# A change to a kernel

A Trainium2 kernel in raw Bass for eight cores. Each change is traced through the code before it is run; then its result is given, and at the end why.

## The inputs

From the reference program:

~~~python
kernel_name = 'mk_conv_preact_d2_conv_nhwc256_80073b'
_drawn_inputs = setup_inputs
def setup_inputs(seed: int = 0):
    np.random.seed(seed)
    _w = jnp.asarray
    def _rec_inputs():
        import jax
        import jax.numpy as jnp
        _gk = jax.random.key(seed)
        x = -0.000125 + 0.9999 * jax.random.normal(jax.random.fold_in(_gk, 1), (8, 128, 128, 256), jnp.float32)
        return x
    x = _rec_inputs()
    def _L0_conv_setup():
        import jax, jax.numpy as jnp
        import numpy as np
        B, H, W, C = (8, 128, 128, 256)
        key = jax.random.key(seed)
        k1, k2 = jax.random.split(key)
        x = jax.random.normal(k1, (B, H, W, C), dtype=jnp.float32)
        gamma = jax.random.normal(k2, (), dtype=jnp.float32)
        return {'x': x, 'gamma': gamma}
    _L0_conv_all = _L0_conv_setup()
    _L0_conv_in = {k: v for k, v in _L0_conv_all.items() if k in ('gamma', )}
    del _L0_conv_all
    def _L1_conv_setup():
        import jax, jax.numpy as jnp
        import numpy as np
        B, H, W, C = (32, 64, 64, 256)
        CROP = 48
        ITER_N = 5
        def _conv2d_same(y, w, b):
            out = jax.lax.conv_general_dilated(y, w, window_strides=(1, 1), padding='SAME', dimension_numbers=('NHWC', 'HWIO', 'NHWC'))
            return out + b
        key = jax.random.key(seed)
        k0, k1, k2 = jax.random.split(key, 3)
        x = jax.random.normal(k0, (B, H, W, C), dtype=jnp.float32)
        w1 = jax.random.normal(k1, (3, 3, C, C), dtype=jnp.float32) * 0.02
        b1 = jnp.zeros((C,), dtype=jnp.float32)
        w2 = jax.random.normal(k2, (3, 3, C, C), dtype=jnp.float32) * 0.02
        b2 = jnp.zeros((C,), dtype=jnp.float32)
        return {'x': x, 'w1': w1, 'b1': b1, 'w2': w2, 'b2': b2}
    _L1_conv_all = _L1_conv_setup()
    _L1_conv_in = {k: v for k, v in _L1_conv_all.items() if k in ('w1', 'b1', 'w2', 'b2', )}
    del _L1_conv_all
    return {
        "x": x,
        "L0_conv_gamma": _L0_conv_in["gamma"],
        "L1_conv_w1": _L1_conv_in["w1"],
        "L1_conv_b1": _L1_conv_in["b1"],
        "L1_conv_w2": _L1_conv_in["w2"],
        "L1_conv_b2": _L1_conv_in["b2"],
    }
def setup_inputs(seed=0):
    import zlib
    import numpy as np
    out = dict(_drawn_inputs(seed))
    spreads = {'L1_conv_b1': (0.0, 0.8), 'L1_conv_b2': (0.0, 0.3)}
    factors = {'L1_conv_w1': 200.0, 'L1_conv_w2': 8.0}
    for name, (base, spread) in spreads.items():
        noise = np.random.default_rng([zlib.crc32(name.encode()), seed]).standard_normal(out[name].shape)
        drawn = base * np.exp(spread * noise) if base else spread * noise
        out[name] = jnp.asarray(drawn.astype(out[name].dtype))
    for name, factor in factors.items():
        out[name] = (out[name] * factor).astype(out[name].dtype)
    return out
~~~

## The kernel

This version passes the check below. Parts that the changes do not touch are left out, as marked.

~~~python
import concourse.bass as bass
from concourse import mybir
from contextlib import ExitStack
f32 = mybir.dt.float32
f16 = mybir.dt.float16
ALU = mybir.AluOpType
ACT = mybir.ActivationFunctionType
AX = mybir.AxisListType
CORES = 8
H, W_, C = 128, 128, 256
N = H * W_
P = 128
KB = C // P
GN = C // 32
NG = C // GN
EPS = 1e-5
CROP = 48
CR0 = (H - CROP) // 2
M = CROP * CROP
NJ = M // C
MAXNEG = -3.0e38
NT = W_
CT = 8
AG = 4
GROUPS = NT // AG
HL = 4
KEEP = 8
CROP_CHUNKS = list(range(CR0 // CT, (CR0 + CROP) // CT))
OTHER_CHUNKS = [c for c in range(NT // CT) if c not in CROP_CHUNKS]
CHUNK_ORDER = OTHER_CHUNKS + CROP_CHUNKS
GROUP_ORDER = [c * (CT // AG) + i for c in CHUNK_ORDER for i in range(CT // AG)]
ALONE = (0, 1, 2, 3, GROUPS - 2, GROUPS - 1)
LOADS = [(GROUP_ORDER[g] * AG, AG if g in ALONE else CT) for g in range(GROUPS) if g in ALONE or g % 2 == 0]
LOAD_OF = [sum(i in ALONE or i % 2 == 0 for i in range(g + 1)) - 1 for g in range(GROUPS)]
KEPT = range(GROUPS - HL - KEEP, GROUPS - HL)
RING_PAIRS = [GROUP_ORDER[g] * (AG // 2) + i for g in range(GROUPS - HL, GROUPS) for i in range(AG // 2)]
OTHER_PAIRS = [c * (CT // 2) + i for c in OTHER_CHUNKS for i in range(CT // 2)]
CROP_PAIRS = [c * (CT // 2) + i for c in CROP_CHUNKS for i in range(CT // 2)]
T_PAIRS, STAGED_PAIRS = OTHER_PAIRS[:4], OTHER_PAIRS[4:]
STAGES = 4
DVE_SUMS = tuple(range(1, 30, 2))
PE_SUMS = tuple(g for g in range(GROUPS) if g not in DVE_SUMS)
FOLD_AFTER = GROUPS - 1
QUADRANT = 32
UNIT_ROWS = 9
UNITS = [(r, min(UNIT_ROWS, CROP - r)) for r in range(0, CROP, UNIT_ROWS)]
CROPMM = [(u, m) for u in range(len(UNITS)) for m in range(KB)]
CB = 3
HEADS_ACT = (0, 2, 4, 6, 8, 10)
TP_BANKS = ("TP0", "TP1")
GRAM_BANKS, CROP_BANKS, COV_BANKS = TP_BANKS + ("G0", "G1"), TP_BANKS + ("MAT",), TP_BANKS + ("ROW",)
MAX_BANKS = GRAM_BANKS + ("COL",)
ROOT_BANKS = TP_BANKS + ("ROW", "MAT")
CHAIN = [("asm", "RRRRRR", GRAM_BANKS), ("rank", "RRTT", MAX_BANKS), ("max", "TT", MAX_BANKS), ("sw", "E", TP_BANKS),
         ("crop1", "S", ()), ("crop3", "SE", CROP_BANKS), ("crop5", "S", ()), ("crop6", "E", CROP_BANKS), ("crop8", "S", ()),
         ("crop9", "E", CROP_BANKS), ("covs", "S" * 7, ()), ("cov", "E", TP_BANKS), ("casm", "EEE", COV_BANKS), ("norm", "SS", ROOT_BANKS)]
CHAIN += [(f"n{i}", "SSE" if i % 2 else "SSSE", ROOT_BANKS) for i in range(6)] + [(f"v{i}", "SSE", ROOT_BANKS) for i in range(4)]
CHAIN += [("w1", "EE", ROOT_BANKS), ("w2", "EE", ROOT_BANKS), ("gate", "EE", ROOT_BANKS)]
def steps_of(chain):
    n, plan, kinds = 0, {}, {"R": 0, "T": 0, "E": 0, "S": 0}
    for stage, kinds_here, _ in chain:
        plan[stage] = []
        for kind in kinds_here:
            plan[stage].append((n, kind, kinds[kind]))
            n, kinds[kind] = n + 1, kinds[kind] + 1
    assert [kinds[k] for k in "RTS"] == [len(RING_PAIRS), len(T_PAIRS), len(STAGED_PAIRS)], kinds
    return plan, kinds["E"]
STEPS, EARLY = steps_of(CHAIN)
ALL_STEPS = [step for stage, *_ in CHAIN for step in STEPS[stage]]
def banks_of(chain):
    used, bank_of, before = {}, [], []
    for stage, _, banks in chain:
        for n, kind, _ in STEPS[stage]:
            if kind == "S":
                bank_of.append(None)
                before.append(None)
                continue
            bank = min(banks, key=lambda b: used.get(b, -1))
            bank_of.append(bank)
            before.append(used.get(bank))
            used[bank] = n
    return bank_of, before
BANK_OF, BANK_BEFORE = banks_of(CHAIN)
LAST_R, LAST_T = (max(i for stage in ("asm", "rank", "max") for _, k, i in STEPS[stage] if k == kind) for kind in "RT")
EARLY_PAIRS = (T_PAIRS + CROP_PAIRS)[:EARLY]
LATE_PAIRS = (T_PAIRS + CROP_PAIRS)[EARLY:] + STAGED_PAIRS
WARM_UP = 24
OBANKS = 6
DVE_EARLY = 12
POOL_EARLY = EARLY - DVE_EARLY
LATE_STORES = [2] * ((len(LATE_PAIRS) - 2) // 2) + [1, 1]
def filling(**steps):
    def fill(stage):
        for n, kind, i in STEPS[stage]:
            if kind in steps:
                steps[kind](n, i)
    return fill
def build(nc, x, gamma, w1, b1, w2, b2, out):
# ... lines 99 to 102 left out
    with ctx:
        def sb(name, shape, dt=f32):
            return ctx.enter_context(nc.sbuf_tensor(name, shape, dt))
        def sem(name):
            return ctx.enter_context(nc.semaphore(name))
# ... lines 108 to 112 left out
        stage = kept[:, 0:STAGES * AG * 2 * C].rearrange("p (s q t c) -> p s q t c", s=STAGES, q=AG // 2, t=2)
        taken = [STAGES * AG * C]
        def over(n):
            words = kept[:, :].bitcast(f32)[:, taken[0]:taken[0] + n]
            taken[0] += n
            assert taken[0] <= KEEP * AG * C
            return words
        ghl = parts[:, :].rearrange("p (k j a c) -> p k j a c", k=KB, j=NJ, a=2)
        accp, accd = sb("accp", [P, AG * C]), sb("accd", [P, AG * C])
        e0, e1 = sb("e0", [P, 2 * C]), sb("e1", [P, 3 * P])
        dgm = sb("dgm", [P, KB, 2, P])
        ident, onesf = sb("ident", [P, P]), sb("onesf", [P, P])
        ident16 = sb("ident16", [P, P], f16)
        ident2 = sb("ident2", [P, 2, P])
        ones16, share = sb("ones16", [P, QUADRANT], f16), sb("share", [P, P])
        i15 = sb("i15", [P, KB, C])
        mask = sb("mask", [P, KB, NG])
        nhalf, half = sb("nhalf", [P, KB]), sb("half", [P, 1])
        vecol = sb("vecol", [P, KB])
        w1c, w2c = (over(KB * C).rearrange("p (k c) -> p k c", k=KB) for _ in range(2))
        b1c, b2c = sb("b1c", [P, KB]), sb("b2c", [P, KB])
        gam = sb("gam", [P, 1])
        gst, gst1 = sb("gst", [P, 2, NG]), sb("gst1", [P, 2, NG])
        sqm, ve = sb("sqm", [P, NG]), sb("ve", [P, NG])
        dgr = sb("dgr", [P, KB, P])
        nm_row, s_row, ns_row = sb("nm_row", [P, C]), over(C), over(C)
        bz_row, beta, unused = sb("bz_row", [P, C]), over(C), sb("unused", [P, C])
        alpha = over(C)
        c0 = sb("c0", [P, NG])
        picks = sb("picks", [P, 2, KB, NG])
        mcol, nmcol, shcol, r0col = (sb(n, [P, KB]) for n in ("mcol", "nmcol", "shcol", "r0col"))
        scol, mwcol, qcol, alphacol = (sb(n, [P, KB]) for n in ("scol", "mwcol", "qcol", "alphacol"))
        mx, nmx, den = sb("mx", [P, KB]), sb("nmx", [P, KB]), sb("den", [P, KB])
        rden, acol = sb("rden", [P, KB]), sb("acol", [P, KB])
        ycol, bzcol, r1col, nb1 = (sb(n, [P, KB]) for n in ("ycol", "bzcol", "r1col", "nb1"))
        stat = sb("stat", [P, 2, KB, P])
        Wm, wsp, wf = sb("Wm", [P, KB, C]), sb("wsp", [P, KB, 2, C], f16), sb("wf", [P, KB, 2, C], f16)
        scores_v, V_v, Q_v = (sb(n, [P, KB, C + 1]) for n in ("scores", "V", "Q"))
        scores, V, Q = (m[:, :, 0:C] for m in (scores_v, V_v, Q_v))
        Sc, dgW = (sb(n, [P, KB, C]) for n in ("Sc", "dgW"))
# ... lines 153 to 161 left out
        def bank(name):
            return ctx.enter_context(nc.psum_tensor(name, [P, 2 * C], f32))
        G0, G1, ROW, MAT, COL, X0 = (bank(n) for n in ("G0", "G1", "ROW", "MAT", "COL", "X0"))
        TP = [bank(f"TP{i}") for i in range(2)]
# ... lines 166 to 170 left out
        C_H, C_Z, C_TR, C_V = 0, 2, 4, 8
# ... lines 172 to 179 left out
        link_sem = sem("dve_link")
# ... lines 181 to 183 left out
        o_done, late_done = sem("o_done"), sem("late_done")
        stored_late, stored_early = sem("stored_late"), sem("stored_early")
        turned_kept = sem("turned_kept")
        turned = [sem(f"turned{i}") for i in range(STAGES)]
        sh_done, sl_done = sem("sh_done"), sem("sl_done")
        early_ps, early_done = sem("early_ps"), sem("early_done")
        scaled_pool, shifted_pool = sem("scaled_pool"), sem("shifted_pool")
        scaled_dve, shifted_dve = sem("scaled_dve"), sem("shifted_dve")
        e = {n: sem("e_" + n) for n in (
            "gsum_done gsum_read fold_d psum_done psum_read sums gram e0 e1 u0 u1 dgm diag ve r0 dgr0 r0row S Sc stat expo den W wsph wsp SW shw shw_read mw Q "
            "qrow ve1 r1 nb1 srow_ps cov c0e c1e cu0 cu1 td tr_ps itr trm sq covS cent A T0 y h1ps hb z zb ez dga alpha q wfh "
            "wf beta").split()}
        block = ctx.enter_context(nc.Block())
        def groups(row):
            return row.rearrange("p (g d) -> p g d", d=GN)
        def spread(cols):
            return cols.rearrange("p (g a) -> p g a", a=1).broadcast_to([P, NG, GN])
        def diag_blocks(k):
            blocks = (e0, e1)[k][:, :].rearrange("p (b c) -> p b c", c=P)
            return blocks[:, 1:3, :] if k else blocks[:, 0:3:2, :]
        def both_rows(row):
            return row[:, :].rearrange("p (a c) -> p a c", a=1).broadcast_to([P, 2, C])
        def split_x(q):
            both = xs[:, 2 * q:2 * q + 2, :].bitcast(f16)
            return both[:, :, 0:C], both[:, :, C:2 * C]
        def ns_bank(i, product, m, columns):
            return ns_ring[(2 * (2 * i + product) + m) % 3][:, 0:columns]
        def part(k, a):
            return xs[:, :, :].bitcast(f16)[:, :, (2 * a + k) * P:(2 * a + k + 1) * P]
        def half_of(g):
            return keep[:, g - KEPT[0]] if g in KEPT else hl[:, g % HL]
        def ring_before(g):
            return g - HL - KEEP if g >= KEPT[-1] else g - HL
        def staged(i):
            return stage[:, (i // 2) % STAGES, i % 2]
        def group_x(g):
            t0 = GROUP_ORDER[g] * AG
            return xs[:, t0:t0 + AG, :]
        @block.sync
        def _(sp):
# ... lines 224 to 237 left out
            sp.dma_start(b1c[:, :], b1.rearrange("(k p) -> p k", p=P),
                         allow_slow_non_contiguous=True).then_inc(small_in, 16)
            sp.dma_start(b2c[:, :], b2.rearrange("(k p) -> p k", p=P),
                         allow_slow_non_contiguous=True).then_inc(small_in, 16)
            for s in range(len(STAGED_PAIRS) // 2):
                t0 = 2 * STAGED_PAIRS[2 * s]
                sp.wait_ge(sl_done, 2 * s + 2)
                sp.dma_start_transpose(xs[:, t0:t0 + AG, :].bitcast(f16).rearrange("p t (b h) -> p (t b) h", h=P),
                                       stage[:, s % STAGES].rearrange("p q t c -> p (q t c)")).then_inc(turned[s % STAGES], 16)
            done = 0
            for n in LATE_STORES:
# ... lines 249 to 251 left out
                sp.dma_start(out_rows[:, t0:t0 + 2 * n, :], xs[:, t0:t0 + 2 * n, :]).then_inc(stored_late, 16)
            sp.wait_ge(stored_late, 16 * len(LATE_STORES))
            sp.wait_ge(stored_early, 16 * (EARLY // 2))
        @block.gpsimd
        def _(pool):
            g = nc.gpsimd
            g.memset(ident[:, :], 0.0)
            g.memset(ones16[:, :], 1.0)
            g.memset(share[:, :], 1.0 / QUADRANT)
            g.memset(onesf[:, :], 1.0)
            g.memset(mask[:, :, :], 1.0)
            g.memset(nhalf[:, :], -0.5)
            g.memset(half[:, :], 0.5).then_inc(pool_const, 1)
            pool.wait_ge(pool_const, 1)
            g.affine_select(out=ident[:, :], in_=ident[:, :], compare_op=ALU.not_equal, fill=1.0, base=0,
                            pattern=[[-1, P]], channel_multiplier=1).then_inc(pool_const, 1)
            g.affine_select(out=mask[:, :, :], in_=mask[:, :, :], compare_op=ALU.is_ge, fill=0.0, base=0,
                            pattern=[[P, KB], [-GN, NG]], channel_multiplier=1).then_inc(pool_const, 1)
            pool.wait_ge(pool_const, 3)
            g.affine_select(out=mask[:, :, :], in_=mask[:, :, :], compare_op=ALU.is_ge, fill=0.0, base=GN - 1,
                            pattern=[[-P, KB], [GN, NG]], channel_multiplier=-1).then_inc(pool_const, 1)
            pool.wait_ge(e["ve"], 1)
            g.tensor_tensor(r0col[:, :], vecol[:, :], nhalf[:, :], ALU.pow).then_inc(e["r0"], 1)
            pool.wait_ge(e["wsph"], 1)
            g.tensor_tensor(wsp[:, :, 1, :], Wm[:, :, :], wsp[:, :, 0, :], ALU.subtract).then_inc(e["wsp"], 1)
            pool.wait_ge(e["ve1"], 1)
            g.tensor_tensor(r1col[:, :], vecol[:, :], nhalf[:, :], ALU.pow).then_inc(e["r1"], 1)
# ... lines 279 to 293 left out
        def _(act):
            copy = lambda o, i: nc.scalar.activation(o, i, ACT.Copy)
            def t_step(n, i):
                q = OTHER_PAIRS[i]
                act.wait_ge(t_done, i + 1)
                copy(split_x(q)[0], step_banks[BANK_OF[n]][:, :].rearrange("p (t c) -> p t c", t=2)).then_inc(hT_done, 1)
            def e_step(n, i):
                q = EARLY_PAIRS[i]
                act.wait_ge(early_ps, i + 1)
                copy(xs[:, 2 * q:2 * q + 2, :], step_banks[BANK_OF[n]][:, :].rearrange("p (t c) -> p t c", t=2)).then_inc(early_done, 1)
            def r_step(n, i):
                t0 = 2 * RING_PAIRS[i]
                act.wait_ge(r_done, i + 1)
                copy(xs[:, t0:t0 + 2, :].bitcast(f16),
                     step_banks[BANK_OF[n]][:, :].bitcast(f16).rearrange("p (t c) -> p t c", t=2)).then_inc(r_copied, 1)
            def s_step(n, i):
                t0 = 2 * STAGED_PAIRS[i]
                if i // 2 >= STAGES:
                    act.wait_ge(turned[(i // 2) % STAGES], 16 * (i // 2 // STAGES))
                copy(staged(i)[:, :, 0:C], xs[:, t0:t0 + 2, :]).then_inc(sh_done, 1)
            fill = filling(R=r_step, T=t_step, E=e_step, S=s_step)
            def fill_after_unit(i):
                if f"crop{i}" in STEPS:
                    fill(f"crop{i}")
            for gr in range(GROUPS):
                act.wait_ge(x_in[LOAD_OF[gr]], 16)
                if gr >= HL and gr not in KEPT:
                    act.wait_ge(gram_read, ring_before(gr) + 1)
                copy(half_of(gr)[:, :, 0:C], group_x(gr)).then_inc(h_done, 1)
            act.wait_ge(e["psum_done"], 1)
            copy(accp[:, 0:2 * C], ROW[:, :]).then_inc(e["psum_read"], 1)
            act.wait_ge(e["gram"], 1)
            copy(e0[:, :], G0[:, :]).then_inc(e["e0"], 1)
            act.wait_ge(l_done, GROUPS)
            act.wait_ge(e["fold_d"], 1)
            fill("asm")
            act.wait_ge(e["expo"], 1)
            for k in range(KB):
                last = nc.scalar.activation(V[:, k, :], scores[:, k, :], ACT.Exp, bias=nmx[:, k:k + 1],
                                            scale=r0col[:, k:k + 1], accum_out=den[:, k:k + 1])
            last.then_inc(e["den"], 1)
            fill("rank")
            fill("max")
            fill("sw")
            act.wait_ge(e["nb1"], 1)
            for i, (u, m) in enumerate(CROPMM):
                row, rows = UNITS[u]
                n, c_0, cn = rows * CROP, row * CROP // NJ, rows * CROP // NJ
                act.wait_ge(crop_ps, i + 1)
                if i >= CB:
                    act.wait_ge(gl_done, i - CB + 1)
                nc.scalar.activation(g32[:, i % CB, 0:n].rearrange("p (h w) -> p h w", h=rows),
                                     crop_banks[i % CB][:, 0:n].rearrange("p (w h) -> p h w", h=rows), ACT.Identity,
                                     bias=nb1[:, m:m + 1], scale=r1col[:, m:m + 1]).then_inc(g32_done, 1)
                if i in HEADS_ACT:
                    act.wait_ge(g32_done, i + 1)
                    copy(ghl[:, m, :, 0, c_0:c_0 + cn],
                         g32[:, i % CB, 0:n].rearrange("p (c j) -> p j c", j=NJ)).then_inc(gh_done, 1)
                fill_after_unit(i)
            act.wait_ge(e["gsum_done"], 1)
            copy(accp[:, 0:2 * C], ROW[:, :]).then_inc(e["gsum_read"], 1)
            fill("covs")
            act.wait_ge(e["cov"], 1)
            copy(e0[:, :], G0[:, :]).then_inc(e["c0e"], 1)
            fill("cov")
            act.wait_ge(e["cent"], 1)
            act.wait_ge(e["itr"], 1)
            for k in range(KB):
                nc.scalar.activation(A[:, k, :], Sc[:, k, :], ACT.Identity, scale=itr[:, 0:1],
# ... lines 363 to 365 left out
            for i, P_next in enumerate((P1m, P2m, P3m)):
                act.wait_ge(mat_ps, 4 * i + 1)
                if i:
                    act.wait_ge(column_moved, i)
                copy(Q_v[:, 0, :], ns_bank(i, 0, 0, C + 1)).then_inc(mat_act, 1)
                fill(f"n{2 * i}")
                for m in range(KB):
                    act.wait_ge(mat_ps, 4 * i + 3 + m)
                    copy(P_next[:, m, :], ns_bank(i, 1, m, C)).then_inc(mat_act, 1)
                fill(f"n{2 * i + 1}")
            for st in ("v0", "v1", "v2", "v3", "w1"):
                fill(st)
            act.wait_ge(e["zb"], 1)
            nc.scalar.activation(qcol[:, :], qcol[:, :], ACT.Exp, scale=-1.0).then_inc(e["ez"], 1)
            fill("w2")
            act.wait_ge(e["wfh"], 1)
            copy(wf[:, :, 0, :], V[:, :, :]).then_inc(e["wf"], 1)
            fill("gate")
            for i in range(0, POOL_EARLY, 2):
                act.wait_ge(shifted_pool, i + 2)
                t0 = 2 * EARLY_PAIRS[i]
                act.dma_start(out_rows[:, t0:t0 + 4, :], xs[:, t0:t0 + 4, :]).then_inc(stored_early, 16)
                if i < DVE_EARLY:
                    act.wait_ge(shifted_dve, i + 2)
                    t0 = 2 * EARLY_PAIRS[POOL_EARLY + i]
                    act.dma_start(out_rows[:, t0:t0 + 4, :], xs[:, t0:t0 + 4, :]).then_inc(stored_early, 16)
        @block.vector
        def _(dve):
# ... lines 394 to 396 left out
            def link(ins):
                links[0] += 1
                ins.then_inc(link_sem, 1)
                dve.wait_ge(link_sem, links[0])
            def t_step(n, i):
                h, l = split_x(T_PAIRS[i])
                dve.wait_ge(hT_done, i + 1)
                tt(l, step_banks[BANK_OF[n]][:, :].rearrange("p (t c) -> p t c", t=2), h, ALU.subtract).then_inc(lT_done, 1)
            def s_step(n, i):
                t0 = 2 * STAGED_PAIRS[i]
                dve.wait_ge(sh_done, i + 1)
                tt(staged(i)[:, :, C:2 * C], xs[:, t0:t0 + 2, :], staged(i)[:, :, 0:C], ALU.subtract).then_inc(sl_done, 1)
            fill = filling(T=t_step, S=s_step)
            def fill_after_unit(i):
                if f"crop{i}" in STEPS:
                    fill(f"crop{i}")
            def column(dst, per_group):
                pick = picks[:, turn[0]]
                turn[0] = 1 - turn[0]
                link(tt(pick, mask[:, :, :],
                        per_group.rearrange("p (a g) -> p a g", a=1).broadcast_to([P, KB, NG]), ALU.mult))
                return v.reduce_sum(dst, pick, AX.X)
            def row_to_column(col, row):
                return [v.tensor_tensor_reduce(out=unused[:, k * P:(k + 1) * P], in0=row[:, k * P:(k + 1) * P], in1=ident[:, :],
                                               scale=1.0, scalar=0.0, op0=ALU.mult, op1=ALU.add, accum_out=col[:, k:k + 1])
                        for k in range(KB)]
            def pieces(product, names):
                e0_in, e1_in, sum0, sum1 = names
                dve.wait_ge(e[product], 1)
                cp(e1[:, :].rearrange("p (b c) -> p b c", c=P)[:, 0:3:2, :],
                   G1[:, P:3 * P].rearrange("p (b c) -> p b c", c=P)).then_inc(e[e1_in], 1)
                dve.wait_ge(e[e1_in], 1)
                tt(e1[:, P:2 * P], G1[:, 0:P], e1[:, 2 * P:3 * P], ALU.add).then_inc(e[sum1], 1)
                dve.wait_ge(e[e0_in], 1)
                tt(e0[:, 0:C], e0[:, 0:C], e0[:, C:2 * C], ALU.add).then_inc(e[sum0], 1)
                dve.wait_ge(e[sum0], 1)
                dve.wait_ge(e[sum1], 1)
            def whole():
                for k, piece in enumerate((e0, e1)):
                    last = tt(Sc[:, k, :], piece[:, 0:C], halves[k][:, 0:C], ALU.add)
                return last
            v.memset(accd[:, :], 0.0).then_inc(accd_done, 1)
            v.memset(i15[:, :, :], 0.0)
            link(v.memset(dgW[:, :, :], 0.0))
# ... lines 441 to 447 left out
            for gr in range(GROUPS):
# ... lines 449 to 453 left out
                if gr in DVE_SUMS:
                    dve.wait_ge(x_in[LOAD_OF[gr]], 16)
                    dve.wait_ge(accd_done, DVE_SUMS.index(gr) + 1)
                    acc = accd[:, :].rearrange("p (t c) -> p t c", t=AG)
                    tt(acc, acc, x_g, ALU.add).then_inc(accd_done, 1)
                if gr == FOLD_AFTER:
                    dve.wait_ge(accd_done, len(DVE_SUMS) + 1)
                    link(tt(accd[:, 0:2 * C], accd[:, 0:2 * C], accd[:, 2 * C:4 * C], ALU.add))
                    tt(accd[:, 0:C], accd[:, 0:C], accd[:, C:2 * C], ALU.add).then_inc(e["fold_d"], 1)
            pieces("gram", ("e0", "e1", "u0", "u1"))
            for k in range(KB):
                tt(dgm[:, k], diag_blocks(k), ident2[:, :, :], ALU.mult).then_inc(e["dgm"], 1)
            dve.wait_ge(e["S"], 1)
            link(whole())
            dve.wait_ge(e["sums"], 1)
            v.reduce_sum(gst[:, 0, :], groups(ROW[:, 0:C]), AX.X)
            for last in row_to_column(scol, ROW[:, 0:C]):
                link(last)
            dve.wait_ge(e["diag"], 1)
            link(v.reduce_sum(gst[:, 1, :], groups(COL[:, C:2 * C]), AX.X))
            link(ts(gst[:, :, :], gst[:, :, :], 1.0 / (GN * N), None, ALU.mult))
            mean = gst[:, 0, :]
            link(tt(sqm[:, :], mean, mean, ALU.mult))
            link(stt(out=ve[:, :], in0=gst[:, 1, :], scalar=EPS, in1=sqm[:, :], op0=ALU.add, op1=ALU.subtract))
            column(vecol[:, :], ve[:, :]).then_inc(e["ve"], 1)
            ts(groups(nm_row[:, :]), spread(mean), -1.0, None, ALU.mult)
            link(column(mcol[:, :], mean))
            ts(nmcol[:, :], mcol[:, :], -1.0, None, ALU.mult)
            link(stt(out=shcol[:, :], in0=mcol[:, :], scalar=-float(N), in1=scol[:, :], op0=ALU.mult, op1=ALU.add))
            dve.wait_ge(e["r0"], 1)
            for k in range(KB):
                last = ts(dgr[:, k, :], ident[:, :], r0col[:, k:k + 1], None, ALU.mult)
            last.then_inc(e["dgr0"], 1)
            for k in range(KB):
                last = stt(out=Sc[:, k, :], in0=nm_row[:, :], scalar=shcol[:, k:k + 1], in1=Sc[:, k, :], op0=ALU.mult, op1=ALU.add)
            link(last)
            for k in range(KB):
                last = stt(out=Sc[:, k, :], in0=ROW[:, 0:C], scalar=nmcol[:, k:k + 1], in1=Sc[:, k, :], op0=ALU.mult,
                           op1=ALU.add)
            last.then_inc(e["Sc"], 1)
            dve.wait_ge(e["r0row"], 1)
            dve.wait_ge(e["Sc"], 1)
            for k in range(KB):
                last = v.tensor_tensor_reduce(out=scores[:, k, :], in0=Sc[:, k, :], in1=MAT[:, 0:C], scale=1.0, scalar=MAXNEG,
                                              op0=ALU.mult, op1=ALU.max, accum_out=mx[:, k:k + 1])
            link(last)
            stt(out=nmx[:, :], in0=mx[:, :], scalar=-1.0, in1=r0col[:, :], op0=ALU.mult, op1=ALU.mult).then_inc(e["expo"], 1)
            for a, col in enumerate((mcol, shcol)):
                last = tt(stat[:, a], onesf[:, :].rearrange("p (a c) -> p a c", a=1).broadcast_to([P, KB, P]),
                          col[:, :].rearrange("p (n a) -> p n a", a=1).broadcast_to([P, KB, P]), ALU.mult)
            last.then_inc(e["stat"], 1)
            for k in range(KB):
                last = stt(out=dgW[:, k, k * P:(k + 1) * P], in0=ident[:, :], scalar=r0col[:, k:k + 1], in1=ident[:, :],
                           op0=ALU.mult, op1=ALU.add)
            link(last)
            dve.wait_ge(e["den"], 1)
            link(v.reciprocal(rden[:, :], den[:, :]))
            dve.wait_ge(gamma_in, 16)
# ... lines 512 to 516 left out
            dve.wait_ge(e["W"], 1)
            cp(wsp[:, :, 0, :], Wm[:, :, :]).then_inc(e["wsph"], 1)
            fill("rank")
            dve.wait_ge(e["SW"], 1)
            for k in range(KB):
                last = tt(Q[:, k, :], halves[k][:, 0:C], Wm[:, k, :], ALU.mult)
            last.then_inc(e["Q"], 1)
            dve.wait_ge(e["shw"], 1)
            v.reduce_sum(gst1[:, 0, :], groups(ROW[:, C:2 * C]), AX.X).then_inc(e["shw_read"], 1)
            fill("max")
            dve.wait_ge(e["qrow"], 1)
            link(v.reduce_sum(gst1[:, 1, :], groups(MAT[:, 0:C]), AX.X))
            link(ts(gst1[:, :, :], gst1[:, :, :], 1.0 / (GN * N), None, ALU.mult))
            ymean = gst1[:, 0, :]
            link(tt(sqm[:, :], ymean, ymean, ALU.mult))
            link(stt(out=ve[:, :], in0=gst1[:, 1, :], scalar=EPS, in1=sqm[:, :], op0=ALU.add, op1=ALU.subtract))
            column(vecol[:, :], ve[:, :]).then_inc(e["ve1"], 1)
            link(column(ycol[:, :], ymean))
            dve.wait_ge(e["mw"], 1)
            for last in row_to_column(mwcol, ROW[:, 0:C]):
                link(last)
            link(stt(out=bzcol[:, :], in0=mwcol[:, :], scalar=-1.0, in1=ycol[:, :], op0=ALU.mult, op1=ALU.subtract))
# ... lines 539 to 541 left out
            link(tt(c0[:, :], ymean, mean, ALU.add))
            dve.wait_ge(r_done, len(RING_PAIRS))
            for i, (u, m) in enumerate(CROPMM):
                row, rows = UNITS[u]
# ... lines 546 to 550 left out
                else:
                    link(cp(ghl[:, m, :, 0, c_0:c_0 + cn], g))
                tt(ghl[:, m, :, 1, c_0:c_0 + cn], g, ghl[:, m, :, 0, c_0:c_0 + cn], ALU.subtract).then_inc(gl_done, 1)
                fill_after_unit(i)
            fill("covs")
# ... lines 556 to 575 left out
            v.reciprocal(itr[:, 0:1], tr[:, 0:1]).then_inc(e["itr"], 1)
            ts(trm[:, 0:1], tr[:, 0:1], 1.0 / M, None, ALU.mult).then_inc(e["trm"], 1)
            for k in range(KB):
                dve.wait_ge(e["A"], k + 1)
# ... lines 580 to 583 left out
            def vector_in(make):
                mv[0] += 1
                dve.wait_ge(mv_ps, mv[0])
                make(COL[:, C_V + KB * mv[0]:C_V + KB * (mv[0] + 1)]).then_inc(mv_in, 1)
            def plain(dst):
                return lambda ps: cp(vec[:, dst, :], ps)
            def by_t(dst, src):
                def make(ps):
                    link(ts(hid[:, 0, :], src, 1.5, None, ALU.mult))
                    return stt(out=vec[:, dst, :], in0=ps, scalar=-0.5, in1=hid[:, 0, :], op0=ALU.mult, op1=ALU.add)
                return make
# ... lines 595 to 621 left out
            dve.wait_ge(e["sq"], 1)
            ts(vec[:, 0, :], vec[:, 8, :], sq[:, 0:1], 1.0 / C, ALU.mult, ALU.mult).then_inc(e["y"], 1)
            fill("v3")
            dve.wait_ge(e["h1ps"], 1)
            dve.wait_ge(small_in, 2 * 16)
            link(tt(hid[:, 0, :], COL[:, C_H:C_H + KB], b1c[:, :], ALU.add))
            ts(hid[:, 1, :], hid[:, 0, :], 0.0, None, ALU.max).then_inc(e["hb"], 1)
            fill("w1")
            dve.wait_ge(e["z"], 1)
            tt(qcol[:, :], COL[:, C_Z:C_Z + KB], b2c[:, :], ALU.add).then_inc(e["zb"], 1)
            dve.wait_ge(e["ez"], 1)
            link(ts(qcol[:, :], qcol[:, :], 1.0, None, ALU.add))
# ... lines 634 to 651 left out
            for i, q in enumerate(LATE_PAIRS):
                pair, step = POOL_EARLY + i // 4 * 2 + i % 2, i % 4 // 2
                if pair < EARLY:
                    dst = xs[:, 2 * EARLY_PAIRS[pair]:2 * EARLY_PAIRS[pair] + 2, :]
                    if step == 0:
                        tt(dst, dst, both_rows(COL[:, C:2 * C]), ALU.mult).then_inc(scaled_dve, 1)
                    else:
                        dve.wait_ge(scaled_dve, pair - POOL_EARLY + 1)
                        tt(dst, dst, both_rows(COL[:, 0:C]), ALU.add).then_inc(shifted_dve, 1)
                dve.wait_ge(o_done, i + 1)
                tt(xs[:, 2 * q:2 * q + 2, :], obanks[i % OBANKS][:, :].rearrange("p (t c) -> p t c", t=2),
                   both_rows(beta), ALU.add).then_inc(late_done, 1)
        @block.tensor
        def _(pe):
            mm = nc.tensor.matmul
            def free_bank(n):
                before = BANK_BEFORE[n]
                if before is not None:
                    _, kind, i = ALL_STEPS[before]
                    pe.wait_ge(dict(R=r_copied, T=lT_done, E=early_done)[kind], i + 1)
            def t_step(n, i):
                q = T_PAIRS[i]
                free_bank(n)
                for t in range(2):
                    for k in range(KB):
                        last = nc.tensor.transpose(step_banks[BANK_OF[n]][:, (KB * t + k) * P:(KB * t + k + 1) * P],
                                                   xs[:, 2 * q + t, k * P:(k + 1) * P], ident[:, :])
                last.then_inc(t_done, 1)
            def r_step(n, i):
                gr, j = GROUPS - HL + i // (AG // 2), i % (AG // 2)
                free_bank(n)
                ps = step_banks[BANK_OF[n]][:, :].bitcast(f16)
                for b in range(8):
                    last = nc.tensor.transpose(ps[:, b * P:(b + 1) * P],
                                               hl[:, gr % HL, 2 * j + b // 4, (b % 4) * P:(b % 4 + 1) * P], ident16[:, :])
                last.then_inc(r_done, 1)
            def product(ps, q, w):
                terms = [(a, k, b) for k in range(KB) for a, b in ((0, 0), (0, 1), (1, 0))]
                for t in range(2):
                    for j, (a, k, b) in enumerate(terms):
                        last = mm(ps[:, t * C:(t + 1) * C], part(k, a)[:, 2 * q + t, :], w[:, k, b, :],
                                  start=(j == 0), stop=(j + 1 == len(terms)))
                return last
            def e_step(n, i):
                free_bank(n)
                if i < len(T_PAIRS):
                    pe.wait_ge(lT_done, i + 1)
                product(step_banks[BANK_OF[n]], EARLY_PAIRS[i], wsp).then_inc(early_ps, 1)
            fill = filling(R=r_step, T=t_step, E=e_step)
            def fill_after_unit(i):
                if f"crop{i}" in STEPS:
                    fill(f"crop{i}")
            def mat(ps, lhs, rhs, ready=lambda k: None):
                for k in range(KB):
                    ready(k)
                    last = [mm(ps[m], lhs[:, k, m * P:(m + 1) * P], rhs[:, k, :], start=(k == 0), stop=(k == KB - 1))
                            for m in range(KB)]
                return last
            def matvec(col, lhs, rhs, n=KB):
                for m in range(KB):
                    for k in range(n):
                        last = mm(COL[:, col + m:col + m + 1], lhs[:, k, m * P:(m + 1) * P], rhs(k), start=(k == 0),
                                  stop=(k == n - 1))
                return last
            def row_of(ps, lhs, rhs):
                for k in range(KB):
                    last = mm(ps, lhs(k), rhs(k), start=(k == 0), stop=(k == KB - 1))
                return last
            def transposed_pieces(names):
                e0_in, e1_in, sum0 = names
                top, low = halves
                tr = nc.tensor.transpose
                pe.wait_ge(e[e1_in], 1)
                tr(top[:, P:C], e1[:, 0:P], ident[:, :])
                tr(low[:, P:C], e1[:, 2 * P:3 * P], ident[:, :])
                pe.wait_ge(e[e0_in], 1)
                tr(top[:, 0:P], e0[:, C:C + P], ident[:, :])
                pe.wait_ge(e[sum0], 1)
                return tr(low[:, 0:P], e0[:, P:C], ident[:, :])
            def row_from_diagonal(ready, ps, done):
                pe.wait_ge(e[ready], 1)
                for k in range(KB):
                    last = mm(ps[:, k * P:(k + 1) * P], onesf[:, :], dgr[:, k, :], start=True, stop=True)
                last.then_inc(e[done], 1)
# ... lines 736 to 739 left out
            for gr in range(GROUPS):
                pe.wait_ge(l_done, gr + 1)
                if gr in PE_SUMS:
# ... lines 743 to 745 left out
                    if gr == PE_SUMS[-1]:
                        last.then_inc(e["psum_done"], 1)
                for t in range(AG):
                    h = half_of(gr)[:, t, :]
                    io = dict(start=(gr == 0 and t == 0), stop=(gr == GROUPS - 1 and t == AG - 1))
                    mm(G0[:, :], h[:, 0:P], h, **io)
                    last = mm(G1[:, 0:3 * P], h[:, P:C], h[:, P:2 * C], **io)
                last.then_inc(gram_read if gr + 1 < GROUPS else e["gram"], 1)
            pe.wait_ge(e["fold_d"], 1)
            pe.wait_ge(e["psum_read"], 1)
            mm(ROW[:, 0:C], onesf[:, :], accd[:, 0:C], start=True, stop=False)
            mm(ROW[:, 0:C], share[:, :], accp[:, 0:C], start=False, stop=False)
            mm(ROW[:, 0:C], share[:, :], accp[:, C:2 * C], start=False, stop=True).then_inc(e["sums"], 1)
            transposed_pieces(("e0", "e1", "u0")).then_inc(e["S"], 1)
            pe.wait_ge(e["dgm"], 2)
            for k in range(KB):
                for a in range(2):
                    last = mm(COL[:, C + k * P:C + (k + 1) * P], onesf[:, :], dgm[:, k, a, :], start=(a == 0), stop=(a == 1))
            last.then_inc(e["diag"], 1)
            fill("asm")
            row_from_diagonal("dgr0", MAT[:, 0:C], "r0row")
            fill("rank")
            fill("max")
            pe.wait_ge(e["W"], 1)
            pe.wait_ge(e["Sc"], 1)
            mat([ps[:, 0:C] for ps in halves], Sc, Wm)[1].then_inc(e["SW"], 1)
            pe.wait_ge(e["stat"], 1)
            row_of(ROW[:, C:2 * C], lambda k: stat[:, 1, k, :], lambda k: Wm[:, k, :]).then_inc(e["shw"], 1)
            def crop_product(i):
                u, m = CROPMM[i]
                row, rows = UNITS[u]
                ps = crop_banks[i % CB][:, 0:rows * CROP].rearrange("p (w h) -> p w h", h=rows)
                if i >= CB:
                    pe.wait_ge(g32_done, i - CB + 1)
                terms = [(k, w, a) for k in range(KB) for w, a in ((0, 0), (1, 0), (0, 1))]
                for j, (k, w, a) in enumerate(terms):
                    src = part(k, a)[:, CR0:CR0 + CROP, CR0 + row:CR0 + row + rows]
                    last = mm(ps, wsp[:, k, w, m * P:(m + 1) * P], src, start=(j == 0), stop=(j + 1 == len(terms)))
                last.then_inc(crop_ps, 1)
            pe.wait_ge(e["wsp"], 1)
            fill("sw")
            pe.wait_ge(e["Q"], 1)
            row_of(MAT[:, 0:C], lambda k: onesf[:, :], lambda k: Q[:, k, :]).then_inc(e["qrow"], 1)
            pe.wait_ge(turned_kept, 16 * KEEP)
            pe.wait_ge(r_copied, len(RING_PAIRS))
            crop_product(0)
            pe.wait_ge(r_copied, LAST_R + 1)
            pe.wait_ge(lT_done, LAST_T + 1)
            pe.wait_ge(e["shw_read"], 1)
            row_of(ROW[:, 0:C], lambda k: stat[:, 0, k, :], lambda k: Wm[:, k, :]).then_inc(e["mw"], 1)
            for i in range(1, len(CROPMM)):
                crop_product(i)
                fill_after_unit(i)
            pe.wait_ge(gl_done, len(CROPMM))
            for i in range(NJ * KB):
                j, k = divmod(i, KB)
                last = mm(ROW[QUADRANT * (i % 4):QUADRANT * (i % 4 + 1), :], ones16[:, :],
                          ghl[:, k, j, :, :].rearrange("p a c -> p (a c)"), start=(i < 4), stop=(i + 4 >= NJ * KB))
            last.then_inc(e["gsum_done"], 1)
            for i in range(NJ * KB):
                j, k = divmod(i, KB)
# ... lines 807 to 810 left out
                if i == 5:
                    pe.wait_ge(e["gsum_read"], 1)
                    mm(ROW[:, 0:C], share[:, :], accp[:, 0:C], start=True, stop=False)
                    mm(ROW[:, 0:C], share[:, :], accp[:, C:2 * C], start=False, stop=True).then_inc(e["srow_ps"], 1)
            last.then_inc(e["cov"], 1)
            fill("cov")
            transposed_pieces(("c0e", "c1e", "cu0")).then_inc(e["covS"], 1)
            pe.wait_ge(e["td"], 1)
            mm(COL[:, C_TR:C_TR + 2], onesf[:, :], td[:, :], start=True, stop=True).then_inc(e["tr_ps"], 1)
            fill("casm")
            pe.wait_ge(e["cent"], 1)
            fill("norm")
            mv = [0]
            def vector(matrix, v):
                if mv[0]:
                    pe.wait_ge(mv_in, mv[0])
                mv[0] += 1
                matvec(C_V + KB * mv[0], matrix, v).then_inc(mv_ps, 1)
            def column(i):
                return lambda k: vec[:, i, k:k + 1]
            for i, (P_now, T_now) in enumerate(((A_v, T0m), (scores_v, T1m), (V_v, T2m))):
                def operands(k):
                    if i == 0:
                        pe.wait_ge(e["A"], k + 1)
                        pe.wait_ge(e["T0"], k + 1)
                    else:
                        pe.wait_ge(mat_act, 3 * i - 1 + k)
                        pe.wait_ge(mat_dve, 3 * i - 1 + k)
                def b_ready(k):
                    pe.wait_ge((mat_act, mat_dve)[k], 3 * i + 1)
# ... lines 841 to 861 left out
            pe.wait_ge(e["hb"], 1)
            matvec(C_Z, w2c, lambda k: hid[:, 1, k:k + 1]).then_inc(e["z"], 1)
            fill("w2")
            row_from_diagonal("dga", COL[:, C:2 * C], "alpha")
# ... lines 866 to 876 left out
_INS = ["x", "L0_conv_gamma", "L1_conv_w1", "L1_conv_b1", "L1_conv_w2", "L1_conv_b2"]
def kernel(**inputs):
# ... lines 879 to 884 left out
    for name in _INS:
# ... lines 886 to 890 left out
        args.append(nc.dram_tensor(f"in_{name}", shape, _mybir.dt.from_np(a.dtype), kind="ExternalInput").ap())
    args.append(nc.dram_tensor("out_0", (1, H, W_, C), f32, kind="ExternalOutput").ap())
# ... lines 893 to 897 left out
~~~

## The check

Each version is built for the chip and then run in the instruction-level simulator with its race detector on. The run must end, and the outputs must be finite and agree with the reference within bounds. A version can fail by a data race, a semaphore race, a deadlock, NaN or inf, wrong values, a read of memory that it has not written, or a refusal by the build. The simulator fills memory that was never written with NaN and refuses most reads of bytes that still belong to an earlier tile.

## Change 1, to the kernel above

~~~diff
--- before.py
+++ after.py
@@ -51,7 +51,7 @@
 GRAM_BANKS, CROP_BANKS, COV_BANKS = TP_BANKS + ("G0", "G1"), TP_BANKS + ("MAT",), TP_BANKS + ("ROW",)
 MAX_BANKS = GRAM_BANKS + ("COL",)
 ROOT_BANKS = TP_BANKS + ("ROW", "MAT")
-CHAIN = [("asm", "RRRRRR", GRAM_BANKS), ("rank", "RRTT", MAX_BANKS), ("max", "TT", MAX_BANKS), ("sw", "E", TP_BANKS),
+CHAIN = [("asm", "RRR", GRAM_BANKS), ("asm2", "RRR", GRAM_BANKS), ("rank", "RRTT", MAX_BANKS), ("max", "TT", MAX_BANKS), ("sw", "E", TP_BANKS),
          ("crop1", "S", ()), ("crop3", "SE", CROP_BANKS), ("crop5", "S", ()), ("crop6", "E", CROP_BANKS), ("crop8", "S", ()),
          ("crop9", "E", CROP_BANKS), ("covs", "S" * 7, ()), ("cov", "E", TP_BANKS), ("casm", "EEE", COV_BANKS), ("norm", "SS", ROOT_BANKS)]
 CHAIN += [(f"n{i}", "SSE" if i % 2 else "SSSE", ROOT_BANKS) for i in range(6)] + [(f"v{i}", "SSE", ROOT_BANKS) for i in range(4)]
@@ -81,7 +81,7 @@
             used[bank] = n
     return bank_of, before
 BANK_OF, BANK_BEFORE = banks_of(CHAIN)
-LAST_R, LAST_T = (max(i for stage in ("asm", "rank", "max") for _, k, i in STEPS[stage] if k == kind) for kind in "RT")
+LAST_R, LAST_T = (max(i for stage in ("asm", "asm2", "rank", "max") for _, k, i in STEPS[stage] if k == kind) for kind in "RT")
 EARLY_PAIRS = (T_PAIRS + CROP_PAIRS)[:EARLY]
 LATE_PAIRS = (T_PAIRS + CROP_PAIRS)[EARLY:] + STAGED_PAIRS
 WARM_UP = 24
@@ -125,6 +125,7 @@
         ident16 = sb("ident16", [P, P], f16)
         ident2 = sb("ident2", [P, 2, P])
         ones16, share = sb("ones16", [P, QUADRANT], f16), sb("share", [P, P])
+        group_inv, share_inv = sb("group_inv", [P, P]), sb("share_inv", [P, P])
         i15 = sb("i15", [P, KB, C])
         mask = sb("mask", [P, KB, NG])
         nhalf, half = sb("nhalf", [P, KB]), sb("half", [P, 1])
@@ -135,12 +136,12 @@
         gst, gst1 = sb("gst", [P, 2, NG]), sb("gst1", [P, 2, NG])
         sqm, ve = sb("sqm", [P, NG]), sb("ve", [P, NG])
         dgr = sb("dgr", [P, KB, P])
-        nm_row, s_row, ns_row = sb("nm_row", [P, C]), over(C), over(C)
+        s_row, ns_row = over(C), over(C)
         bz_row, beta, unused = sb("bz_row", [P, C]), over(C), sb("unused", [P, C])
         alpha = over(C)
         c0 = sb("c0", [P, NG])
         picks = sb("picks", [P, 2, KB, NG])
-        mcol, nmcol, shcol, r0col = (sb(n, [P, KB]) for n in ("mcol", "nmcol", "shcol", "r0col"))
+        mcol, nmcol, shcol, nshcol, r0col = (sb(n, [P, KB]) for n in ("mcol", "nmcol", "shcol", "nshcol", "r0col"))
         scol, mwcol, qcol, alphacol = (sb(n, [P, KB]) for n in ("scol", "mwcol", "qcol", "alphacol"))
         mx, nmx, den = sb("mx", [P, KB]), sb("nmx", [P, KB]), sb("den", [P, KB])
         rden, acol = sb("rden", [P, KB]), sb("acol", [P, KB])
@@ -190,7 +191,7 @@
         scaled_pool, shifted_pool = sem("scaled_pool"), sem("shifted_pool")
         scaled_dve, shifted_dve = sem("scaled_dve"), sem("shifted_dve")
         e = {n: sem("e_" + n) for n in (
-            "gsum_done gsum_read fold_d psum_done psum_read sums gram e0 e1 u0 u1 dgm diag ve r0 dgr0 r0row S Sc stat expo den W wsph wsp SW shw shw_read mw Q "
+            "whole scol gsum_done gsum_read fold_d psum_done psum_read sums gram e0 e1 u0 u1 dgm diag ve r0 dgr0 r0row S Sc stat expo den W wsph wsp SW shw shw_read mw Q "
             "qrow ve1 r1 nb1 srow_ps cov c0e c1e cu0 cu1 td tr_ps itr trm sq covS cent A T0 y h1ps hb z zb ez dga alpha q wfh "
             "wf beta").split()}
         block = ctx.enter_context(nc.Block())
@@ -258,6 +259,8 @@
             g.memset(ident[:, :], 0.0)
             g.memset(ones16[:, :], 1.0)
             g.memset(share[:, :], 1.0 / QUADRANT)
+            g.memset(group_inv[:, :], 1.0 / (GN * N))
+            g.memset(share_inv[:, :], 1.0 / (GN * N * QUADRANT))
             g.memset(onesf[:, :], 1.0)
             g.memset(mask[:, :, :], 1.0)
             g.memset(nhalf[:, :], -0.5)
@@ -327,6 +330,11 @@
             act.wait_ge(l_done, GROUPS)
             act.wait_ge(e["fold_d"], 1)
             fill("asm")
+            act.wait_ge(e["r0"], 1)
+            for k in range(KB):
+                last = nc.scalar.activation(dgr[:, k, :], ident[:, :], ACT.Identity, scale=r0col[:, k:k + 1])
+            last.then_inc(e["dgr0"], 1)
+            fill("asm2")
             act.wait_ge(e["expo"], 1)
             for k in range(KB):
                 last = nc.scalar.activation(V[:, k, :], scores[:, k, :], ACT.Exp, bias=nmx[:, k:k + 1],
@@ -466,26 +474,21 @@
             dve.wait_ge(e["S"], 1)
             link(whole())
             dve.wait_ge(e["sums"], 1)
-            v.reduce_sum(gst[:, 0, :], groups(ROW[:, 0:C]), AX.X)
-            for last in row_to_column(scol, ROW[:, 0:C]):
-                link(last)
+            v.reduce_sum(gst[:, 0, :], groups(ROW[:, 0:C]), AX.X).then_inc(e["whole"], 1)
             dve.wait_ge(e["diag"], 1)
             link(v.reduce_sum(gst[:, 1, :], groups(COL[:, C:2 * C]), AX.X))
-            link(ts(gst[:, :, :], gst[:, :, :], 1.0 / (GN * N), None, ALU.mult))
             mean = gst[:, 0, :]
             link(tt(sqm[:, :], mean, mean, ALU.mult))
             link(stt(out=ve[:, :], in0=gst[:, 1, :], scalar=EPS, in1=sqm[:, :], op0=ALU.add, op1=ALU.subtract))
             column(vecol[:, :], ve[:, :]).then_inc(e["ve"], 1)
-            ts(groups(nm_row[:, :]), spread(mean), -1.0, None, ALU.mult)
             link(column(mcol[:, :], mean))
-            ts(nmcol[:, :], mcol[:, :], -1.0, None, ALU.mult)
-            link(stt(out=shcol[:, :], in0=mcol[:, :], scalar=-float(N), in1=scol[:, :], op0=ALU.mult, op1=ALU.add))
-            dve.wait_ge(e["r0"], 1)
-            for k in range(KB):
-                last = ts(dgr[:, k, :], ident[:, :], r0col[:, k:k + 1], None, ALU.mult)
-            last.then_inc(e["dgr0"], 1)
-            for k in range(KB):
-                last = stt(out=Sc[:, k, :], in0=nm_row[:, :], scalar=shcol[:, k:k + 1], in1=Sc[:, k, :], op0=ALU.mult, op1=ALU.add)
+            ts(nmcol[:, :], mcol[:, :], -float(GN * N), None, ALU.mult)
+            dve.wait_ge(e["scol"], 1)
+            link(stt(out=shcol[:, :], in0=mcol[:, :], scalar=-1.0 / GN, in1=X0[:, C:C + KB], op0=ALU.mult, op1=ALU.add))
+            link(ts(nshcol[:, :], shcol[:, :], -float(GN * N), None, ALU.mult))
+            for k in range(KB):
+                last = stt(out=groups(Sc[:, k, :]), in0=spread(mean), scalar=nshcol[:, k:k + 1], in1=groups(Sc[:, k, :]),
+                           op0=ALU.mult, op1=ALU.add)
             link(last)
             for k in range(KB):
                 last = stt(out=Sc[:, k, :], in0=ROW[:, 0:C], scalar=nmcol[:, k:k + 1], in1=Sc[:, k, :], op0=ALU.mult,
@@ -497,6 +500,7 @@
                 last = v.tensor_tensor_reduce(out=scores[:, k, :], in0=Sc[:, k, :], in1=MAT[:, 0:C], scale=1.0, scalar=MAXNEG,
                                               op0=ALU.mult, op1=ALU.max, accum_out=mx[:, k:k + 1])
             link(last)
+            dve.wait_ge(e["r0"], 1)
             stt(out=nmx[:, :], in0=mx[:, :], scalar=-1.0, in1=r0col[:, :], op0=ALU.mult, op1=ALU.mult).then_inc(e["expo"], 1)
             for a, col in enumerate((mcol, shcol)):
                 last = tt(stat[:, a], onesf[:, :].rearrange("p (a c) -> p a c", a=1).broadcast_to([P, KB, P]),
@@ -526,7 +530,6 @@
             fill("max")
             dve.wait_ge(e["qrow"], 1)
             link(v.reduce_sum(gst1[:, 1, :], groups(MAT[:, 0:C]), AX.X))
-            link(ts(gst1[:, :, :], gst1[:, :, :], 1.0 / (GN * N), None, ALU.mult))
             ymean = gst1[:, 0, :]
             link(tt(sqm[:, :], ymean, ymean, ALU.mult))
             link(stt(out=ve[:, :], in0=gst1[:, 1, :], scalar=EPS, in1=sqm[:, :], op0=ALU.add, op1=ALU.subtract))
@@ -753,16 +756,24 @@
                 last.then_inc(gram_read if gr + 1 < GROUPS else e["gram"], 1)
             pe.wait_ge(e["fold_d"], 1)
             pe.wait_ge(e["psum_read"], 1)
-            mm(ROW[:, 0:C], onesf[:, :], accd[:, 0:C], start=True, stop=False)
-            mm(ROW[:, 0:C], share[:, :], accp[:, 0:C], start=False, stop=False)
-            mm(ROW[:, 0:C], share[:, :], accp[:, C:2 * C], start=False, stop=True).then_inc(e["sums"], 1)
+            mm(ROW[:, 0:C], group_inv[:, :], accd[:, 0:C], start=True, stop=False)
+            mm(ROW[:, 0:C], share_inv[:, :], accp[:, 0:C], start=False, stop=False)
+            mm(ROW[:, 0:C], share_inv[:, :], accp[:, C:2 * C], start=False, stop=True).then_inc(e["sums"], 1)
             transposed_pieces(("e0", "e1", "u0")).then_inc(e["S"], 1)
             pe.wait_ge(e["dgm"], 2)
             for k in range(KB):
                 for a in range(2):
-                    last = mm(COL[:, C + k * P:C + (k + 1) * P], onesf[:, :], dgm[:, k, a, :], start=(a == 0), stop=(a == 1))
+                    last = mm(COL[:, C + k * P:C + (k + 1) * P], group_inv[:, :], dgm[:, k, a, :], start=(a == 0), stop=(a == 1))
             last.then_inc(e["diag"], 1)
+            pe.wait_ge(e["whole"], 1)
+            for m in range(KB):
+                terms = [(accd, 0, group_inv), (accp, 0, share_inv), (accp, C, share_inv)]
+                for j, (acc, c_0, weight) in enumerate(terms):
+                    last = mm(X0[:, C + m:C + m + 1], acc[:, c_0 + m * P:c_0 + (m + 1) * P], weight[:, 0:1], start=(j == 0),
+                              stop=(j + 1 == len(terms)))
+            last.then_inc(e["scol"], 1)
             fill("asm")
+            fill("asm2")
             row_from_diagonal("dgr0", MAT[:, 0:C], "r0row")
             fill("rank")
             fill("max")
@@ -785,7 +796,7 @@
             pe.wait_ge(e["wsp"], 1)
             fill("sw")
             pe.wait_ge(e["Q"], 1)
-            row_of(MAT[:, 0:C], lambda k: onesf[:, :], lambda k: Q[:, k, :]).then_inc(e["qrow"], 1)
+            row_of(MAT[:, 0:C], lambda k: group_inv[:, :], lambda k: Q[:, k, :]).then_inc(e["qrow"], 1)
             pe.wait_ge(turned_kept, 16 * KEEP)
             pe.wait_ge(r_copied, len(RING_PAIRS))
             crop_product(0)
~~~

### Trace

1. Hunks in order.
 - `CHAIN`: "asm" RRRRRR becomes "asm" RRR plus "asm2" RRR. `LAST_R` also scans "asm2".
 - New SBUF `group_inv` and `share_inv` (512 B each) and `nshcol` (8 B). `nm_row` (1024 B) goes.
 - New semaphores `whole` and `scol`.
 - Pool: two more memsets, before the `half` memset that increments `pool_const`.
 - ACT: builds `dgr` and increments `dgr0` between "asm" and "asm2".
 - DVE: drops the `scol` row-to-column work, the `gst` scaling, `nm_row` and the `dgr` build. It reads X0[:, C:C+KB] and builds `nshcol`, and the `r0` wait moves down to `nmx`.
 - DVE: the `gst1` scaling goes.
 - PE: scaled weights for sums, diag and qrow; a new column product into X0; `fill("asm2")`.

2. Does the split change banks or totals? `steps_of` numbers steps in chain order, so n=0..5 remain R 0..5, and the assert on counts holds. The banks are n0 TP0, n1 TP1, n2 G0, n3 G1, n4 TP0 (before 0) and n5 TP1 (before 1), as before. In "rank", n6 takes COL (never used), n7 G0 (before 2), n8 G1 (before 3) and n9 TP0 (before 4). `LAST_R` is max over R 0..7 = 7. Nothing moves.

3. Can the new ACT wait on `r0` deadlock?
 - PE asm2 needs only `r_copied` >= 1 and >= 2, supplied by ACT "asm" (three copies). So PE reaches `row_from_diagonal("dgr0", ...)` without ACT asm2.
 - ACT needs `r0`, which Pool gives after `ve`. DVE gives `ve` after `sums`, `whole()` and `diag`, and PE issues sums, S and diag before it waits for `whole`.
 - PE's `whole` wait is met by the DVE `reduce_sum` of ROW, which needs S and sums, both issued earlier.
 - DVE's `scol` wait is met by PE before any fill. The chain has no cycle.
 - Later, ACT's `expo` needs `r0row`, which PE issues before "rank". PE n7, n8 and n9 wait for copies 3, 4 and 5; copies 4 and 5 belong to ACT asm2, which precedes the `expo` wait. This closes.

4. ACT's `dgr` build. `scale=r0col[:, k:k+1]` is a per-partition pointer, legal for this engine, and the passing code uses the same form with `r1col`. Who orders `ident` before ACT? Pool waits `pool_const` 3 after the `ident` affine_select, and only later issues the `r0` instruction. ACT waits `r0`, so `ident` is complete. `last.then_inc(e["dgr0"], 1)` sits on k=1; the Trainium skill's PSUM page calls ScalarE's queue strict FIFO, so k=0 comes before it. PE reads `dgr` after `dgr0`. The `r0row` wait on DVE precedes any later rewrite of `dgr` for `dga`.

5. New constants. Pool writes `group_inv` and `share_inv` ahead of the increment on `half`, exactly where `share` and `onesf` are written. PE's early wait on `pool_const` is in left-out lines. PE has however waited for `dgm` or `fold_d` by then; whether these cover Pool depends on unseen waits. The old `share` and `onesf` needed the same cover before the same matmuls, and the new memsets sit under the same increment, so an unseen wait that covers `share` covers these too.

6. X0 columns C and C+1. Can PE hit X0 while DVE reads it in `whole()`? DVE runs `link(whole())`, then `reduce_sum(...).then_inc(e["whole"], 1)`; PE waits on `whole`, so both halves have been read. `start=(j == 0)` clears bits over the whole bank, but nobody is accumulating there and data stays. For m=0 the three terms finish before m=1 starts, so the second clear harms nothing. DVE reads `X0[:, C:C + KB]` after `scol`. The next visible PE write to X0 can be `mat(...)` into `halves`, behind `e["Sc"]`, which follows the `shcol` read. The X0 read is the only PSUM input of that instruction, since `mcol` is in SBUF.

7. The operands of that product: lhsT is `acc[:, c_0 + m*P : c_0 + (m+1)*P]`, 128x128, and rhs is `weight[:, 0:1]`, so out is [128, 1]. `accd[:, 0:C]` is folded (PE waited `fold_d`). `accp` is ready through `psum_read`, and ACT rewrites it only after `gsum_done`, later in PE order.

8. Arithmetic. GN*N = 8*16384 = 2^17, and share_inv is 2^-22, both exact.
 - ROW is now s/2^17, so the group sum is the mean directly. COL's diag is likewise scaled.
 - X0 = s_c/2^17. `shcol` = s_c/2^17 - m/8 = (s_c - N*m)/2^17.
 - `nshcol` = -2^17 * shcol = -(s_c - N*m). Times mean, this equals the old nm_row * shcol.
 - `nmcol` = -2^17 * m, times ROW (s/2^17), is -m*s as before.
 - `stat[:,1]` holds scaled shcol, so shw is already divided; qrow uses `group_inv`. Both match the dropped `gst1` scaling. `stat[:,0]` holds unscaled `mcol`, so `mw` is unchanged. Every visible use agrees.

9. DVE hazards. Is `gst[:, 0]` complete before `sqm`? A later linked `reduce_sum` on the same in-order engine finishes first. `nmcol` is unlinked but followed by the linked `shcol` and `nshcol`. `nshcol` is linked before it serves as a pointer scalar. The new `stt` uses `groups(Sc)` and `spread(mean)`, both [P, 32, 8], start partition 0, written in place at identical addresses. `link(last)` precedes the second Sc pass.

10. The removed `r0` wait guarded `dgr`, `nmx` and `dgW`. `dgr` is now on ACT; `nmx` has its own wait; `dgW` follows it. Removing the early wait lets DVE read ROW sooner, and PE's next ROW write waits for `W`. COL is rewritten by n6 only after `dgr0`, which follows `ve` and thus the COL read. MAT is written after `dgr0`, which also follows `whole()`.

11. Left-out lines: a remaining use of `nm_row`, or of `scol` before a new write, would break; no printed line has one. Space: +1024 +8 -1024 bytes, so growth is 8 B before padding; the full total cannot be formed because several buffers are left out.

12. Weighing. No step found a fault. The riskiest new access is the PE write into X0 beside `halves`; it is closed by the `whole` increment behind `link(whole())` and by the `Sc` wait before the next write. What remains is an unseen reader of a dropped name, or a budget with no slack at all. The forecast is that the version should pass.

Verdict before the run: it passes the check (chance of passing: 85 in 100).

### Result

The version passed the check. It also gave the right result on a Trainium2 chip.

## Why change 1 passed

A near version failed with a data race:

~~~text
PsumBankConflict: PSUM bank conflict (core 0): DVE READ(COL) and the earlier PE WRITE(COL) both use PSUM bank 4, partitions 0-31, and nothing orders them: the earlier instruction is PE instruction #365 and engine DVE is only synchronized with PE instructions through #359.
Prior Instruction I-1589 :  PE Matmult out=[dt.float32@COL_set+3:[[512, 128], [1, 1]]] in=[dt.float32@share_inv_set:[[128, 128], [1, 1]], dt.float32@accp_set+384:[[1024, 128], [1, 128]]] start_tensor_calc=False stop_tensor_calc=True tile_size=(128, 128) tile_position=(0, 0)  update:S[e_scol]++1
[cut]
~~~

From that version to this one:

~~~diff
--- before.py
+++ after.py
@@ -192,5 +192,5 @@
         scaled_dve, shifted_dve = sem("scaled_dve"), sem("shifted_dve")
         e = {n: sem("e_" + n) for n in (
-            "scol gsum_done gsum_read fold_d psum_done psum_read sums gram e0 e1 u0 u1 dgm diag ve r0 dgr0 r0row S Sc stat expo den W wsph wsp SW shw shw_read mw Q "
+            "whole scol gsum_done gsum_read fold_d psum_done psum_read sums gram e0 e1 u0 u1 dgm diag ve r0 dgr0 r0row S Sc stat expo den W wsph wsp SW shw shw_read mw Q "
             "qrow ve1 r1 nb1 srow_ps cov c0e c1e cu0 cu1 td tr_ps itr trm sq covS cent A T0 y h1ps hb z zb ez dga alpha q wfh "
             "wf beta").split()}
@@ -475,5 +475,5 @@
             link(whole())
             dve.wait_ge(e["sums"], 1)
-            v.reduce_sum(gst[:, 0, :], groups(ROW[:, 0:C]), AX.X)
+            v.reduce_sum(gst[:, 0, :], groups(ROW[:, 0:C]), AX.X).then_inc(e["whole"], 1)
             dve.wait_ge(e["diag"], 1)
             link(v.reduce_sum(gst[:, 1, :], groups(COL[:, C:2 * C]), AX.X))
@@ -485,5 +485,5 @@
             ts(nmcol[:, :], mcol[:, :], -float(GN * N), None, ALU.mult)
             dve.wait_ge(e["scol"], 1)
-            link(stt(out=shcol[:, :], in0=mcol[:, :], scalar=-1.0 / GN, in1=COL[:, C_Z:C_Z + KB], op0=ALU.mult, op1=ALU.add))
+            link(stt(out=shcol[:, :], in0=mcol[:, :], scalar=-1.0 / GN, in1=X0[:, C:C + KB], op0=ALU.mult, op1=ALU.add))
             link(ts(nshcol[:, :], shcol[:, :], -float(GN * N), None, ALU.mult))
             for k in range(KB):
@@ -766,8 +766,9 @@
                     last = mm(COL[:, C + k * P:C + (k + 1) * P], group_inv[:, :], dgm[:, k, a, :], start=(a == 0), stop=(a == 1))
             last.then_inc(e["diag"], 1)
+            pe.wait_ge(e["whole"], 1)
             for m in range(KB):
                 terms = [(accd, 0, group_inv), (accp, 0, share_inv), (accp, C, share_inv)]
                 for j, (acc, c_0, weight) in enumerate(terms):
-                    last = mm(COL[:, C_Z + m:C_Z + m + 1], acc[:, c_0 + m * P:c_0 + (m + 1) * P], weight[:, 0:1], start=(j == 0),
+                    last = mm(X0[:, C + m:C + m + 1], acc[:, c_0 + m * P:c_0 + (m + 1) * P], weight[:, 0:1], start=(j == 0),
                               stop=(j + 1 == len(terms)))
             last.then_inc(e["scol"], 1)
~~~

The place most easily broken is the new column product on PE, which runs while DVE is still reading statistics from PSUM. In the near version those six matmuls wrote `COL[:, C_Z + m:C_Z + m + 1]` right after the increment of `diag`. DVE, released by `diag`, was then reading `groups(COL[:, C:2 * C])`. The columns differ but the bank is the same.

The message fits. DVE is synchronized through PE #359, and the write is #365, six matmuls later (2 values of m times 3 terms), carrying `e_scol`. The message does not print the DVE instruction; that it is the `diag` `reduce_sum` is likely.

The deciding rule is in the Trainium skill's PSUM page and in the message: two engines must not touch one bank and quadrant unordered, even at disjoint columns.

This version writes `X0[:, C + m:C + m + 1]`, so nothing touches `COL` during that read. `pe.wait_ge(e["whole"], 1)` stands behind `link(whole())` on DVE, so reads of `halves` are finished first. DVE reads `X0[:, C:C + KB]` only after `scol`. The later `mat(...)` into `halves` waits for `Sc`, which follows that read. That `halves` contains `X0` is likely; its definition is not printed.

The trace in hindsight. The forecast was right. Step 6 decided it, naming the `X0` write and closing it by `whole` and `Sc`; step 10 noted that `COL` is rewritten only after its read. Recounted: banks n6 to n9, the copy counts 3, 4 and 5, 2^17, 2^-22 and the 8 B growth all hold. Step 6 took the make-up of `halves` from unprinted lines; step 5 left PE's early wait on `pool_const` open, and step 11 left unseen uses of `nm_row` and `scol` and the space total. The passing run found no fault in any of these.

To carry over. When a change adds small matmuls into spare columns of a PSUM bank, check which engine may still be reading any column of that bank after the last increment PE gave it, and find the wait that orders that read before the new write.
